# A change to a kernel

A Trainium2 kernel in raw Bass. Each change is traced through the code before it is run; then its result is given, and at the end why.

## The inputs

From the reference program:

~~~python
kernel_name = 'mk_adj_preln_d1_adj_r2_0b76ef'
_drawn_inputs = setup_inputs
def setup_inputs(seed: int=0):
    np.random.seed(seed)
    _w = jnp.asarray
    def _rec_inputs():
        import jax
        import jax.numpy as jnp
        _gk = jax.random.key(seed)
        x = -0.0005207 + 1.001 * jax.random.normal(jax.random.fold_in(_gk, 1), (4096, 128), jnp.float32)
        _w = (1.0 + jnp.arange(4096, dtype=jnp.float32)) ** (-0.5)
        _w = _w / _w.mean()
        _pij = jnp.clip(0.00195312 * _w[:, None] * _w[None, :], 0.0, 1.0)
        _a = jax.random.uniform(jax.random.fold_in(_gk, 2), (4096, 4096)) < _pij
        adj = _a.astype(jnp.int32)
        return (x, adj)
    x, adj = _rec_inputs()
    def _L0_gnn_setup():
        import jax, jax.numpy as jnp
        import numpy as np
        N, IN_DIM, OUT_DIM = (4096, 128, 128)
        NEG_INF = -1000000000.0
        key = jax.random.key(seed)
        k1, k2, k3, k4 = jax.random.split(key, 4)
        X = jax.random.normal(k1, (N, IN_DIM), dtype=jnp.float32)
        A = jax.random.randint(k2, (N, N), 0, 2).astype(jnp.int32)
        W_fc = jax.random.normal(k3, (IN_DIM, OUT_DIM), dtype=jnp.float32) * (1.0 / np.sqrt(IN_DIM))
        b_fc = jnp.zeros((OUT_DIM,), dtype=jnp.float32)
        w_att = jax.random.normal(k4, (2 * OUT_DIM,), dtype=jnp.float32) * (1.0 / np.sqrt(2 * OUT_DIM))
        b_att = jnp.zeros((), dtype=jnp.float32)
        return {'X': X, 'A': A, 'W_fc': W_fc, 'b_fc': b_fc, 'w_att': w_att, 'b_att': b_att}
    _L0_gnn_all = _L0_gnn_setup()
    _L0_gnn_in = {k: v for k, v in _L0_gnn_all.items() if k in ('W_fc', 'b_fc', 'w_att', 'b_att')}
    del _L0_gnn_all
    return {'x': x, 'adj': adj, 'L0_gnn_W_fc': _L0_gnn_in['W_fc'], 'L0_gnn_b_fc': _L0_gnn_in['b_fc'], 'L0_gnn_w_att': _L0_gnn_in['w_att'], 'L0_gnn_b_att': _L0_gnn_in['b_att']}
def setup_inputs(seed=0):
    import zlib
    import numpy as np
    out = dict(_drawn_inputs(seed))
    spreads = {'L0_gnn_b_fc': (0.0, 0.1)}
    factors = {}
    for name, (base, spread) in spreads.items():
        noise = np.random.default_rng([zlib.crc32(name.encode()), seed]).standard_normal(out[name].shape)
        drawn = base * np.exp(spread * noise) if base else spread * noise
        out[name] = jnp.asarray(drawn.astype(out[name].dtype))
    for name, factor in factors.items():
        out[name] = (out[name] * factor).astype(out[name].dtype)
    return out
~~~

## The kernel

This version passes the check below. Parts that the changes do not touch are left out, as marked.

~~~python
from contextlib import ExitStack
import concourse.bass as bass
from concourse import mybir
P = 128
BLOCK = 512
ALU = mybir.AluOpType
ACT = mybir.ActivationFunctionType
BF16 = mybir.dt.bfloat16
F32 = mybir.dt.float32
F32R = mybir.dt.float32r
I32 = mybir.dt.int32
AX_X = mybir.AxisListType.X
# ... lines 13 to 19 stand in the diff
HIGH_BITS = -4096
# ... lines 21 to 27 stand in the diff
STAGES = [(0, 4), (4, 8), (8, 16), (16, 32)]
SPANS = [(0, 8), (8, 16), (16, 32)]
def units_of(tiles):
    out = []
    for g, step in enumerate(STEPS):
        out += [(g, t, step) for t in range(0, tiles, step)]
    return out
def gnn_kernel(nc, x, adj_0, adj_1, adj_2, adj_3, adj, w_fc, w_fc_t_and_a, b_a_b_att, out):
    N, D = x.shape
    T = N // P
    PER = BLOCK // P
    CHUNKS = T // PER
    STAGE_OF = [next(k for k, (t0, t1) in enumerate(STAGES) if t0 <= t < t1) for t in range(T)]
    adj_g = [adj_0, adj_1, adj_2, adj_3]
    UNITS = units_of(T)
    FIRST = [min(n for n, u in enumerate(UNITS) if u[0] == g) for g in range(len(GROUPS))]
    COUNT = [sum(u[0] == g for u in UNITS) for g in range(len(GROUPS))]
# ... lines 45 to 50 stand in the diff
        return next(i for i, (t0, t1) in enumerate(SPLITS) if t0 <= t < t1)
    BLOCKS = WIDE_ROWS // PER
    COLS = [step * GROUPS[g][1] * P for g, _, step in UNITS]
# ... lines 54 to 66 stand in the diff
        def sb(name, shape, dt):
            return ctx.enter_context(nc.sbuf_tensor(name, shape, dt))
        def sem(name):
            return ctx.enter_context(nc.semaphore(name))
        ring = sb("ring", [P, RING, 8 * BLOCK], I32)
        mask = sb("mask", [P, MASKS, 4 * BLOCK], F32R)
        mask_16 = mask[:].rearrange("p m n -> p (m n)").bitcast(BF16).rearrange("p (m n two) -> p m n two", m=MASKS, two=2)
        x_sb = sb("x_sb", [P, T, D], F32)
        relu = sb("relu", [P, T, D], F32)
        features = sb("features", [P, T, 2, D + 1], F32R)
# ... lines 77 to 83 stand in the diff
        turned_sums = den_rows[:]
        w_cols = sb("w_cols", [P, T, 32], BF16)
        pick = sb("pick", [P, 4], F32)
        half_steep = sb("half_steep", [P, 1], F32)
        w_sb = sb("w_sb", [P, D], F32)
# ... lines 89 to 96 left out
        b_row = lines[:, 0:D]
        a_row = lines[:, D:3 * D].rearrange("p (c d) -> p c d", c=2)
# ... lines 99 to 106 stand in the diff
        var = sb("var", [P, T], F32)
        rstd = sb("rstd", [P, T], F32)
# ... lines 109 to 112 left out
        d_raw = sb("d_raw", [P, T], F32)
        w_j = sb("w_j", [P, T], F32)
        w_rest = sb("w_rest", [P, T], F32)
# ... lines 116 to 124 stand in the diff
        ab_prod = a_wide[:]
        b_logits = sb("b_logits", [P, 2], F32)
        v_square = sb("v_square", [P, 1], F32)
        fits = sb("fits", [P, 2], F32)
        flag = sb("flag", [P, 1], I32)
        wide = ring[:].rearrange("p r n -> p (r n)")[:, 0:4 * N].rearrange("p (b j) -> p b j", j=N)
        gen_adj = wide[:, 0, :]
        gen_d = wide[:, 1, :].bitcast(F32)
        gen_score = wide[:, 2, :].bitcast(F32)
# ... lines 134 to 140 stand in the diff
        gen_inv_sum = sb("gen_inv_sum", [P, 1], F32)
        d_scratch = nc.dram_tensor("d_scratch", [P, T], F32)
        bank = ctx.enter_context(nc.psum_tensor("bank", [P, 8, BLOCK], F32))
# ... lines 144 to 151 stand in the diff
        w_T_and_a_landed = sem("w_T_and_a_landed")
        w_landed = sem("w_landed")
# ... lines 154 to 156 left out
        pair_landed = [sem(f"pair_landed{c}") for c in range(RING)]
# ... lines 158 to 176 left out
        w_ready = sem("w_ready")
# ... lines 178 to 187 left out
        sums_copied = sem("sums_copied")
        fours_done = sem("fours_done")
        units_done = sem("units_done")
        row_sums_done = sem("row_sums_done")
# ... lines 192 to 204 stand in the diff
        den_read = sem("den_read")
        products_done = sem("products_done")
        results_ready = sem("results_ready")
# ... lines 208 to 215 stand in the diff
        out_stored = sem("out_stored")
        gen_d_ready = sem("gen_d_ready")
# ... lines 218 to 236 left out
        def unit_landed(engine, n):
            pair = n // 2
            if pair == 0:
# ... lines 240 to 245 stand in the diff
            before = n - MASKS
            if before < 0:
                return
            if UNITS[before][0] == 0:
                engine.wait_ge(fours_done, before // 4 + 1)
            elif closes(before):
                engine.wait_ge(row_sums_done, rows_before(UNITS[before][0] + 1))
            else:
                engine.wait_ge(units_done, sum(UNITS[m][0] > 0 and not closes(m) for m in range(before + 1)))
        block = ctx.enter_context(nc.Block())
        @block.sync
        def _(sp):
            def slot_free(pair):
                after = 2 * (pair - RING) + 2
                sp.wait_ge(masks_ready, after)
                if shared_before(after) > 0:
                    sp.wait_ge(shares_ready, shared_before(after))
            def load_x(k):
                tiles = slice(*STAGES[k])
                sp.dma_start(x_sb[:, tiles, :], x_v[:, tiles, :]).then_inc(x_landed[k], 16)
            load_x(0)
            load_x(1)
            for i in range(2):
                half = slice(i * 4 * BLOCK, (i + 1) * 4 * BLOCK)
                sp.dma_start(ring[:, 0, half], adj_g[0][0][:, half]).then_inc(first_landed[i], 16)
            load_x(2)
            for pair in range(1, LAST_PAIR):
                g, t0, step = UNITS[2 * pair]
# ... lines 274 to 280 stand in the diff
            sp.dma_start(ring[:, LAST_PAIR % RING, 0:4 * BLOCK], adj_g[LAST_GROUP][3][:, 0:4 * BLOCK]).then_inc(next_to_last_landed, 16)
            for i in range(PER):
                cols = slice((PER + i) * BLOCK, (PER + i + 1) * BLOCK)
                sp.dma_start(ring[:, LAST_PAIR % RING, cols], adj_g[LAST_GROUP][3][:, cols]).then_inc(last_landed[i], 16)
            for k in range((T - PER) // PER):
                if k < BLOCKS:
                    sp.wait_ge(results_ready, k + 1)
                else:
                    sp.wait_ge(row_products_read, (1, 3, 4)[k - BLOCKS])
                rows = slice(k * PER, (k + 1) * PER)
                sp.dma_start(out_v[:, rows, :], x_sb[:, rows, :]).then_inc(out_stored, 16)
            for m in range(1, PER, 2):
                row = T - PER + m
                sp.wait_ge(last_results_ready, m + 1)
                sp.dma_start(out_v[:, row, :], x_sb[:, row, :]).then_inc(out_stored, 16)
            sp.wait_ge(path_chosen, 1)
            general = sp.value_load(flag[0:1, 0:1], min_val=0, max_val=1)
            with sp.If(general != 0):
                sp.wait_ge(gen_d_ready, 1)
                sp.dma_start(d_scratch.ap(), d_logit[:]).then_inc(gen_d_stored, 16)
                sp.wait_ge(gen_d_stored, 16)
                sp.dma_start(gen_d, d_scratch.ap().rearrange("p t -> (p t)").partition_broadcast(P)).then_inc(gen_d_landed, 16)
                sp.wait_ge(out_stored, 16 * ((T - PER) // PER + PER))
                with sp.Fori(0, T) as s:
                    sp.wait_ge(gen_tile_free, s + 1)
                    sp.dma_start(gen_adj, adj_v[:, bass.ds(s, 1), :].rearrange("p o j -> p (o j)")).then_inc(gen_rows_landed, 16)
                    sp.dma_start(gen_x[:], x_v[:, bass.ds(s, 1), :].rearrange("p o d -> p (o d)")).then_inc(gen_rows_landed, 16)
                    sp.wait_ge(gen_result_ready, s + 1)
                    sp.dma_start(out_v[:, bass.ds(s, 1), :].rearrange("p o d -> p (o d)"), gen_x[:]).then_inc(gen_out_stored, 16)
                    sp.wait_ge(gen_out_stored, s * 16 + 16)
                    sp.sem_inc(gen_tile_free, 1)
            sp.end_ifs()
        @block.gpsimd
        def _(pool):
            nc.gpsimd.memset(ones_row[:], 1.0).then_inc(ones_ready, 1)
            nc.gpsimd.memset(half_steep[:], -0.5 * STEEP).then_inc(half_steep_ready, 1)
            nc.gpsimd.memset(ident[:], 0.0).then_inc(cleared, 1)
# ... lines 318 to 328 left out
            for k, (t0, t1) in enumerate(STAGES):
                tiles = slice(t0, t1)
                pool.wait_ge(w_ready, k + 1)
                nc.gpsimd.tensor_copy(w_cols[:, tiles, 0], w_j[:, tiles]).then_inc(pool_chain, 1)
                pool.wait_ge(pool_chain, 3 * k + 1)
                nc.gpsimd.tensor_tensor(w_rest[:, tiles], w_j[:, tiles], w_cols[:, tiles, 0], ALU.subtract).then_inc(pool_chain, 1)
# ... lines 335 to 339 left out
            nc.gpsimd.partition_all_reduce(neg_min_all[:], neg_min[:], P, RMAX).then_inc(neg_min_all_ready, 1)
        @block.scalar
        def _(act):
            act.dma_start(w_T_and_a[:], w_fc_t_and_a).then_inc(w_T_and_a_landed, 16)
            act.dma_start(line[:], b_a_b_att.unsqueeze(0)).then_inc(line_landed, 16)
            act.dma_start(w_sb[:], w_fc).then_inc(w_landed, 16)
            def weigh(u):
                t0, t1 = SPLITS[u]
# ... lines 348 to 353 left out
            def take_high(u):
                t0, t1 = SPLITS[u]
                act.wait_ge(high_bits_ready, u + 1)
                nc.scalar.copy(features[:, t0:t1, 0, 0:D],
                               high_bits[:, u % 2, 0:(t1 - t0) * D].bitcast(F32).rearrange("p (t d) -> p t d", d=D)).then_inc(high_ready, 1)
            def relu_tiles(t0, t1):
                for t in range(t0, t1):
                    nc.scalar.activation(relu[:, t, :], x_sb[:, t, :], ACT.Relu, bias=neg_mean[:, t:t + 1]).then_inc(relu_ready, 1)
            LATE = SPANS[1][0]
            def late_means(t0, t1):
                if t0 in (SPANS[1][0], SPANS[2][0]):
                    act.wait_ge(x_landed[STAGE_OF[t0]], 16)
                for t in range(t0, t1):
                    nc.scalar.activation(features[:, t, 1, 0:D], x_sb[:, t, :], ACT.Copy, scale=-1.0 / D,
                                         accum_out=neg_mean[:, t:t + 1]).then_inc(late_means_ready, 1)
            def late_squares(t0, t1):
                for t in range(t0, t1):
                    act.wait_ge(late_means_ready, t - LATE + 1)
                    nc.scalar.activation(features[:, t, 0, 0:D], x_sb[:, t, :], ACT.Square, bias=neg_mean[:, t:t + 1],
                                         accum_out=var[:, t:t + 1]).then_inc(squares_ready, 1)
# ... lines 374 to 380 stand in the diff
            nc.scalar.copy(v_rows[:].rearrange("p c d -> p (c d)"), ps_v).then_inc(v_rows_ready, 1)
            relu_tiles(4, 8)
# ... lines 383 to 400 left out
            nc.scalar.copy(lines[:], ps_lines).then_inc(lines_ready, 1)
# ... lines 402 to 419 left out
            def share(n):
                begin, cols = n % 2 * COLS[n], COLS[n]
# ... lines 422 to 424 left out
                nc.scalar.activation(mask[:, n % MASKS, cols - part:cols], ring[:, n // 2 % RING, begin + cols - part:begin + cols],
                                     ACT.Sigmoid, bias=half_steep[:], scale=STEEP).then_inc(shares_ready, 1)
            def copy_row_sums(g):
                if g == 1:
                    act.wait_ge(products_done, BLOCKS)
                else:
                    act.wait_ge(turned, 2 * (g - 1))
                for b in range(GROUPS[g][1]):
                    act.wait_ge(row_sums_done, rows_before(g) + b + 1)
                    nc.scalar.copy(sums[:, b, :], bank[:, BANKS[g][b], 0:WIDE]).then_inc(row_sums_copied, 1)
            def copy_turned(k, tiles):
                act.wait_ge(turned, k + 1)
                if k == 0:
# ... lines 438 to 452 stand in the diff
                        copy_row_sums(g - 1)
                share(n)
                if (g, local) in ((2, 7), (3, 3)):
                    copy_turned(2 * (g - 2), 4)
# ... lines 457 to 474 stand in the diff
                with act.Fori(0, T) as s:
                    act.wait_ge(gen_scores_ready, s + 1)
                    nc.scalar.activation(gen_prob, gen_score, ACT.Exp, bias=gen_neg_max[:],
                                         accum_out=gen_sum[:]).then_inc(gen_probs_ready, 1)
                    for k in range(CHUNKS):
                        act.wait_ge(gen_transposed, s * CHUNKS + k + 1)
                        if k >= 2:
                            act.wait_ge(gen_products, s * CHUNKS + k - 1)
                        nc.scalar.copy(weighted[:, k % 2, :], ps_transposed[k % 2]).then_inc(gen_probs_T_ready, 1)
# ... lines 484 to 489 stand in the diff
            def link(ins):
                chain[0] += 1
                ins.then_inc(vector_chain, 1)
                dve.wait_ge(vector_chain, chain[0])
            def mask_unit(n):
                begin = n % 2 * COLS[n]
                cols = COLS[n] - share_of(n)
# ... lines 497 to 500 left out
            def mask_quarter(n, i):
# ... lines 502 to 504 left out
                cols = slice(i * BLOCK, (i + 1) * BLOCK)
# ... lines 506 to 525 left out
            def deviations(k, between):
                tiles = slice(*SPANS[k])
                def step(ins, i):
# ... lines 529 to 569 left out
            def scores(k, last_dot=None):
# ... lines 571 to 573 left out
                nc.vector.tensor_tensor(d_raw[:, tiles], d_dot[:, tiles], rstd[:, tiles], ALU.mult).then_inc(d_ready, 1)
            def row_weights(k):
                tiles = slice(*STAGES[k])
                dve.wait_ge(w_ready, k + 1)
                nc.vector.tensor_tensor(w_over_std[:, tiles], w_j[:, tiles], rstd[:, tiles], ALU.mult).then_inc(w_over_std_ready, 1)
            def split(u):
                t0, t1 = SPLITS[u]
                cols = (t1 - t0) * D
# ... lines 582 to 587 left out
                nc.vector.tensor_tensor(features[:, t0:t1, 1, 0:D], weighted[:, u % 2, 0:cols].rearrange("p (t d) -> p t d", d=D),
                                        high_bits[:, u % 2, 0:cols].bitcast(F32).rearrange("p (t d) -> p t d", d=D),
                                        ALU.subtract).then_inc(low_ready, 1)
            def inverse_of(g):
                r0, width = GROUPS[g]
                rows = slice(r0, r0 + width)
                if g == 0:
# ... lines 595 to 622 stand in the diff
                                                          op0=ALU.mult, op1=ALU.add)
# ... lines 624 to 636 stand in the diff
            for t in range(0, 8):
                last = stats_of(t)
            link(last)
# ... lines 640 to 646 stand in the diff
            mask_quarter(0, 2)
            mask_quarter(0, 3)
# ... lines 649 to 686 left out
            for n in range(20, LAST):
                g = UNITS[n][0]
                local = n - FIRST[g]
                mask_unit(n)
                if n == 20:
                    nc.vector.tensor_reduce(neg_min[:], d_raw[:], AX_X, ALU.min, negate=True).then_inc(neg_min_ready, 1)
                if n == 20:
                    dve.wait_ge(lines_ready, 1)
                if n == 21:
                    for i in range(2):
                        last = nc.vector.tensor_tensor(ab_prod[:, i, :], a_row[:, i, :], b_row, ALU.mult)
                    link(last)
                    link(nc.vector.tensor_reduce(b_logits[:], ab_prod, AX_X, ALU.add))
# ... lines 700 to 736 stand in the diff
                        add_parts(range(4))
                    if local == 3:
                        add_parts((4, 5))
                    if local == 10:
                        piece_result(0)
                    if local == 13:
# ... lines 743 to 749 stand in the diff
                                                     ALU.add, ALU.subtract))
                        link(nc.vector.tensor_scalar(v_square[:], v_square[:], -HALF_NORM, -HALF_NORM, ALU.mult, ALU.add))
                        link(nc.vector.tensor_tensor(fits[:, 1:2], fits[:, 1:2], v_square[:], ALU.add))
                        link(nc.vector.scalar_tensor_tensor(out=fits[:, 0:1], in0=fits[:, 1:2], scalar=LOWEST_SCORE,
                                                            in1=fits[:, 0:1], op0=ALU.is_ge, op1=ALU.mult))
                        nc.vector.tensor_scalar(flag[:], fits[:, 0:1], 0.0, None, ALU.is_equal).then_inc(path_chosen, 1)
                if g == 3:
                    if local == 1:
# ... lines 758 to 760 left out
                    if local == 5:
                        piece_result(2)
                    if local == 6:
                        piece_result(3)
            mask_free(dve, LAST)
            for i in range(PER):
                cols = slice(i * BLOCK, (i + 1) * BLOCK)
                dve.wait_ge(last_landed[i], 16)
                far = slice((PER + i) * BLOCK, (PER + i + 1) * BLOCK)
# ... lines 770 to 783 stand in the diff
            with dve.If(general != 0):
                dve.wait_ge(last_results_ready, PER)
                nc.vector.tensor_scalar(d_logit[:], d_raw[:], b_logits[:, 1:2], None, ALU.add).then_inc(gen_d_ready, 1)
                for t in range(T):
                    last = nc.vector.tensor_scalar(relu[:, t, :], relu[:, t, :], rstd[:, t:t + 1], None, ALU.mult)
# ... lines 789 to 795 left out
                nc.vector.tensor_scalar(s_logit[:], s_logit[:], b_logits[:, 0:1], None, ALU.add).then_inc(gen_setup, 1)
# ... lines 797 to 799 left out
                with dve.Fori(0, T) as s:
                    dve.wait_ge(gen_rows_landed, s * 32 + 32)
                    nc.vector.tensor_scalar(gen_score, gen_d, s_logit[:, bass.ds(s, 1)], b_att_col,
                                            ALU.add, ALU.add).then_inc(gen_chain, 1)
                    dve.wait_ge(gen_chain, s * 6 + 1)
                    nc.vector.scalar_tensor_tensor(out=gen_prob, in0=gen_adj, scalar=0.0, in1=gen_score,
                                                   op0=ALU.is_gt, op1=ALU.mult).then_inc(gen_chain, 1)
# ... lines 807 to 809 left out
                    nc.vector.scalar_tensor_tensor(out=gen_score, in0=gen_score, scalar=-NEG_INF, in1=gen_prob,
                                                   op0=ALU.mult, op1=ALU.add).then_inc(gen_chain, 1)
                    dve.wait_ge(gen_chain, s * 6 + 4)
                    nc.vector.tensor_tensor(gen_x[:], gen_x[:], b_row, ALU.add).then_inc(gen_chain, 1)
# ... lines 814 to 818 left out
                    nc.vector.scalar_tensor_tensor(out=gen_x[:], in0=ps_gen, scalar=gen_inv_sum[:], in1=gen_x[:],
                                                   op0=ALU.mult, op1=ALU.add).then_inc(gen_result_ready, 1)
            dve.end_ifs()
        @block.tensor
        def _(pe):
# ... lines 824 to 830 left out
            def masks_of(n):
                if n < LAST:
                    pe.wait_ge(masks_ready, n + 1)
                if n in SHARED:
                    pe.wait_ge(shares_ready, shared_before(n + 1))
# ... lines 836 to 850 left out
            def bank_free(g, b):
                of = BANKS[g][b]
                if g > 1:
                    pe.wait_ge(row_sums_copied, rows_before(g - 1) + BANKS[g - 1].index(of) + 1)
                elif of < BLOCKS:
                    pe.wait_ge(sums_copied, of + 1)
                elif of == DEN_BANK:
                    pe.wait_ge(den_rows_ready, 1)
            def row_sum_of(n, i, b):
                g, t0, _ = UNITS[n]
                t = t0 + i
                if t == 0:
                    bank_free(g, b)
                at = (i * GROUPS[g][1] + b) * P
                last = nc.tensor.matmul(bank[:, BANKS[g][b], 0:WIDE], mask[:, n % MASKS, at:at + P],
                                        features[:, t, :, :].rearrange("p h d -> p (h d)"), start=(t == 0), stop=(t == T - 1))
                if t == T - 1:
                    last.then_inc(row_sums_done, 1)
                return last
            def by_tiles(n):
                g, _, step = UNITS[n]
                masks_of(n)
                for i in range(step):
# ... lines 874 to 889 stand in the diff
                    pe.wait_ge(lines_ready, 1)
                for n in range(first, first + 4):
                    t = UNITS[n][1]
                    for q in range(BLOCKS):
                        last = nc.tensor.matmul(bank[32 * q:32 * q + 32, DEN_BANK, :], w_cols[:, t, :],
                                                mask_16[:, n % MASKS, q * BLOCK:(q + 1) * BLOCK, 1],
                                                start=(t == 0), stop=(t == T - 1), tile_position=(0, 32 * q))
                last.then_inc(fours_done, 1)
            def den_columns():
                pe.wait_ge(den_rows_ready, 1)
                for m in range(PER):
                    last = nc.tensor.matmul(bank[:, SMALL_BANK, m * BLOCKS:(m + 1) * BLOCKS], den_rows[:, m * P:(m + 1) * P], pick[:],
                                            start=True, stop=True)
# ... lines 903 to 912 stand in the diff
                pe.wait_ge(parts_added, k + 1)
                if k == 0:
                    pe.wait_ge(results_ready, BLOCKS)
                else:
                    pe.wait_ge(turned_ready, k)
                first = 4 if k % 2 else 0
                for m in range(2 if k % 2 else 4):
                    last = nc.tensor.transpose(bank[:, OUT_BANK, m * P:(m + 1) * P], sums[:, first + m, 0:D], ident[:])
                last.then_inc(turned, 1)
# ... lines 922 to 928 stand in the diff
                    last = nc.tensor.matmul(bank[:, SMALL_BANK, m * D:(m + 1) * D], turned_sums[:, m * P:(m + 1) * P], w_sb[:],
                                            start=True, stop=True)
                last.then_inc(row_products_done, 1)
            for n in range(0, LAST - 1, 2):
# ... lines 933 to 943 stand in the diff
                if g == 0 and n == 30:
                    pe.wait_ge(w_parts_ready, 1)
                    pe.wait_ge(constants_ready, 1)
                    pe.wait_ge(w_landed, 16)
# ... lines 948 to 961 stand in the diff
                    if local in (6, 10):
                        row_products((local - 6) // 4)
                if g == 3:
                    if local == 0:
                        turn(2)
                    if local == 2:
                        row_products(2)
                        turn(3)
                    if local == 4:
                        row_products(3)
            by_tiles(LAST - 1)
            for i in range(PER):
                pe.wait_ge(last_masks_ready, i + 1)
                for b in range(PER):
# ... lines 976 to 994 stand in the diff
                with pe.Fori(0, T) as s:
# ... lines 996 to 998 left out
                    for k in range(CHUNKS + 1):
                        if k < CHUNKS:
                            if k >= 2:
                                pe.wait_ge(gen_probs_T_ready, s * CHUNKS + k - 1)
# ... lines 1003 to 1006 left out
                        if k >= 1:
                            j = k - 1
                            pe.wait_ge(gen_probs_T_ready, s * CHUNKS + j + 1)
# ... lines 1010 to 1014 left out
                    nc.tensor.matmul(ps_gen, gen_sums_T, w_sb[:], start=True, stop=True).then_inc(gen_out_in_psum, 1)
            pe.end_ifs()
def kernel(x, adj, L0_gnn_W_fc, L0_gnn_b_fc, L0_gnn_w_att, L0_gnn_b_att):
# ... lines 1018 to 1024 left out
    tiles = n // P
    adj_t = adj.reshape(P, tiles, P, tiles).transpose(3, 2, 1, 0).reshape(tiles, P, n)
    parts = {}
    for g, (r0, width) in enumerate(GROUPS):
        step = 2 * STEPS[g]
# ... lines 1030 to 1037 left out
    ins = [nc.dram_tensor(k, v.shape, mybir.dt.from_np(v.dtype), kind="ExternalInput").ap() for k, v in arrays.items()]
# ... lines 1039 to 1041 left out
~~~

## The check

Each version is built for the chip and then run in the instruction-level simulator with its race detector on. The run must end, and the outputs must be finite and agree with the reference within bounds. A version can fail by a data race, a semaphore race, a deadlock, NaN or inf, wrong values, a read of memory that it has not written, or a refusal by the build. The simulator fills memory that was never written with NaN and refuses most reads of bytes that still belong to an earlier tile. The race detector takes semaphore waits and drains, with what follows from them, as order. Queue order serves between TensorE's matmuls and transposes, except in the row-tile case below; on another engine it does not order a compute instruction's write after an earlier compute instruction's read, whatever the distance. It also counts as data races, when nothing orders them, two engines on one PSUM bank and 32-partition quadrant, reads included; two matmuls from different row tiles of one tiling mode into one bank and quadrant; and two Pool instructions in which different Q7 cores both read or both write the same 16 partitions, the cores being counted from each operand's start partition. A wait on an engine's compute instruction covers its earlier compute instructions. Most reads of SBUF or PSUM bytes last written under another tensor's name are refused, padding included.

## Change 1, to the kernel above

~~~diff
--- before.py
+++ after.py
@@ -13,7 +13,8 @@
 RMAX = bass.bass_isa.ReduceOp.max
 NEG_INF = -1.0e9
 EPS = 1.0e-5
-TINY = 1.0e-30
+SHIFT = 40.0
+LEAST = 2.0 ** -80
 MAX_SPREAD = 60.0
 LOWEST_SCORE = -9.0e8
 HALF_NORM = 5.7
@@ -21,7 +22,8 @@
 STEEP = 1000.0
 WIDE_ROWS = 16
 GROUPS = [(0, 16), (16, 6), (22, 6), (28, 4)]
-BANKS = [None, [6, 0, 1, 2, 3, 4], [6, 0, 1, 2, 3, 4], [0, 1, 2, 3]]
+BANKS = [None, [6, 0, 1, 2, 3, 4], [6, 0, 1, 2, 3, 4], [6, 0, 1, 2]]
+TURN_BANKS = [3, 4, 5, 7]
 RING = 4
 MASKS = 6
 STEPS = [1, 2, 2, 4]
@@ -45,6 +47,7 @@
     LAST = len(UNITS) - 1
     LAST_PAIR = LAST // 2
     LAST_GROUP = len(GROUPS) - 1
+    SINGLES = [FIRST[LAST_GROUP] // 2 - 1, FIRST[LAST_GROUP] // 2]
     SPLITS = [(0, 1), (1, 2), (2, 4)] + [(t, t + PER) for t in range(PER, T, PER)]
     assert D == P and all(c % 4 == 0 for c in COUNT)
     def split_of(t):
@@ -54,13 +57,14 @@
     WIDE = 2 * (D + 1)
     SHARED = [n for n, u in enumerate(UNITS) if 20 <= n < LAST and n - FIRST[u[0]] >= (4 if u[0] < 3 else 2)]
     def share_of(n):
-        return 0 if n not in SHARED else BLOCK if UNITS[n][0] == 0 else 2 * BLOCK
+        return BLOCK if n in SHARED else 0
     def shared_before(n):
         return sum(m < n for m in SHARED)
     def local_of(n):
         return n - FIRST[UNITS[n][0]]
     def closes(n):
-        return 0 < UNITS[n][0] < LAST_GROUP and local_of(n) >= COUNT[UNITS[n][0]] - 2
+        g = UNITS[n][0]
+        return 0 < g < LAST_GROUP and local_of(n) >= COUNT[g] - (1 if n // 2 in SINGLES else 2)
     def rows_before(g):
         return GROUPS[g][0] - WIDE_ROWS
     with ExitStack() as ctx:
@@ -77,7 +81,7 @@
         weighted = sb("weighted", [P, 2, PER * D], F32)
         high_bits = sb("high_bits", [P, 2, PER * D], I32)
         row_sum = weighted[:, 0, :].rearrange("p (t d) -> p t d", t=PER)
-        ones_over_n = weighted[:, 1, 0:P]
+        ones_over_n = weighted[:, 1, 0:4]
         sums_T = sb("sums_T", [P, 4, BLOCK], F32)
         sums = sums_T[:].rearrange("p b n -> p (b n)")[:, 0:6 * WIDE].rearrange("p (b n) -> p b n", n=WIDE)
         den_rows = sb("den_rows", [P, BLOCK], F32)
@@ -99,8 +103,7 @@
         b_att_col = lines[:, 3 * D:3 * D + 1]
         ident = sb("ident", [P, P], F32)
         ones_row = sb("ones_row", [1, P], F32)
-        mean_wide = sb("mean_wide", [P, P], F32)
-        mean_H = sb("mean_H", [P, D], F32)
+        least_mean = sb("least_mean", [P, 1], F32)
         stats = sb("stats", [P, T, 6], F32)
         neg_mean = sb("neg_mean", [P, T], F32)
         mean_diff = sb("mean_diff", [P, T], F32)
@@ -116,9 +119,8 @@
         w_bits = sb("w_bits", [P, T], I32)
         w_over_std = sb("w_over_std", [P, T], F32)
         dst_square = sb("dst_square", [P, 1], F32)
-        minus_bound = sb("minus_bound", [P, 1], F32)
+        shift_minus_bound = sb("shift_minus_bound", [P, 1], F32)
         den = sb("den", [P, T], F32)
-        is_empty = sb("is_empty", [P, T], F32)
         inv_den = sb("inv_den", [P, T], F32)
         neg_min = sb("neg_min", [P, 1], F32)
         neg_min_all = sb("neg_min_all", [P, 1], F32)
@@ -134,7 +136,7 @@
         gen_prob = wide[:, 3, :].bitcast(F32)
         d_logit = sb("d_logit", [P, T], F32)
         s_logit = sb("s_logit", [P, T], F32)
-        gen_x = mean_wide
+        gen_x = sb("gen_x", [P, D], F32)
         gen_sums_T = sums_T[:, 0, 0:P]
         gen_neg_max = sb("gen_neg_max", [P, 1], F32)
         gen_sum = sb("gen_sum", [P, 1], F32)
@@ -144,8 +146,7 @@
         DEN_BANK, OUT_BANK, SMALL_BANK = 4, 5, 7
         ps_v = bank[:, 5, 0:2 * D]
         ps_lines = bank[:, 6, 0:3 * D + 1]
-        ps_mean = bank[:, 7, P:2 * P]
-        ps_mean_H = bank[:, 7, 2 * P:3 * P]
+        ps_mean = bank[:, 7, P:P + 4]
         ps_transposed = [bank[:, i, :] for i in range(2)]
         ps_gen_sums = bank[:, 2, 0:P]
         ps_gen = bank[:, 3, 0:D]
@@ -192,13 +193,10 @@
         row_sums_copied = sem("row_sums_copied")
         w_parts_ready = sem("w_parts_ready")
         parts_added = sem("parts_added")
-        last_sums_copied = sem("last_sums_copied")
-        last_sum_moved = sem("last_sum_moved")
         turned = sem("turned")
         turned_ready = sem("turned_ready")
         row_products_done = sem("row_products_done")
         row_products_read = sem("row_products_read")
-        mean_H_ready = sem("mean_H_ready")
         bias_added = sem("bias_added")
         den_rows_ready = sem("den_rows_ready")
         den_in_psum = sem("den_in_psum")
@@ -208,8 +206,10 @@
         last_results_ready = sem("last_results_ready")
         row_sum_ready = sem("row_sum_ready")
         mean_in_psum = sem("mean_in_psum")
-        mean_wide_ready = sem("mean_wide_ready")
-        mean_H_in_psum = sem("mean_H_in_psum")
+        least_mean_ready = sem("least_mean_ready")
+        turn_landed = [sem(f"turn_landed{i}") for i in range(2)]
+        low_copied = sem("low_copied")
+        last_parts_added = sem("last_parts_added")
         neg_min_ready = sem("neg_min_ready")
         neg_min_all_ready = sem("neg_min_all_ready")
         path_chosen = sem("path_chosen")
@@ -240,6 +240,8 @@
                 engine.wait_ge(first_landed[n], 16)
             elif n == LAST - 1:
                 engine.wait_ge(next_to_last_landed, 16)
+            elif pair in SINGLES and n % 2 == 0:
+                engine.wait_ge(turn_landed[SINGLES.index(pair)], 16)
             else:
                 engine.wait_ge(pair_landed[pair % RING], 16 * (pair // RING + (pair % RING > 0)))
         def mask_free(engine, n):
@@ -274,7 +276,13 @@
                 cols = 2 * COLS[2 * pair]
                 if pair >= RING:
                     slot_free(pair)
-                sp.dma_start(ring[:, pair % RING, 0:cols], adj_g[g][t0 // (2 * step)]).then_inc(pair_landed[pair % RING], 16)
+                if pair in SINGLES:
+                    half = cols // 2
+                    sp.dma_start(ring[:, pair % RING, 0:half], adj_g[g][t0 // (2 * step)][:, 0:half]).then_inc(turn_landed[SINGLES.index(pair)], 16)
+                    sp.dma_start(ring[:, pair % RING, half:cols],
+                                 adj_g[g][t0 // (2 * step)][:, half:cols]).then_inc(pair_landed[pair % RING], 16)
+                else:
+                    sp.dma_start(ring[:, pair % RING, 0:cols], adj_g[g][t0 // (2 * step)]).then_inc(pair_landed[pair % RING], 16)
                 if pair == 2:
                     load_x(3)
             slot_free(LAST_PAIR)
@@ -374,7 +382,7 @@
             def row_weights_of(k):
                 tiles = slice(*STAGES[k])
                 act.wait_ge(d_ready, k + 1)
-                nc.scalar.activation(w_j[:, tiles], d_raw[:, tiles], ACT.Exp, bias=minus_bound[:]).then_inc(w_ready, 1)
+                nc.scalar.activation(w_j[:, tiles], d_raw[:, tiles], ACT.Exp, bias=shift_minus_bound[:]).then_inc(w_ready, 1)
             act.wait_ge(means_ready, 1)
             relu_tiles(0, 4)
             act.wait_ge(v_in_psum, 1)
@@ -438,15 +446,19 @@
                     act.wait_ge(den_in_psum, 1)
                 else:
                     act.wait_ge(row_products_done, k)
-                nc.scalar.copy(turned_sums[:, 0:tiles * P], bank[:, OUT_BANK, 0:tiles * P]).then_inc(turned_ready, 1)
+                nc.scalar.activation(turned_sums[:, 0:tiles * P], bank[:, OUT_BANK, 0:tiles * P], ACT.Identity,
+                                     bias=least_mean[:]).then_inc(turned_ready, 1)
             act.wait_ge(half_steep_ready, 1)
             for n in SHARED:
                 g, local = UNITS[n][0], local_of(n)
                 if g > 0 and n == SHARED[shared_before(FIRST[g])]:
                     if g == 1:
+                        act.wait_ge(mean_in_psum, 1)
+                        nc.scalar.activation(least_mean[:], ps_mean[:, 0:1], ACT.Copy, scale=LEAST).then_inc(least_mean_ready, 1)
+                        act.wait_ge(least_mean_ready, 1)
                         for b in range(BLOCKS):
                             act.wait_ge(sums_done, b + 1)
-                            nc.scalar.copy(sums_T[:, b, :], bank[:, b, :]).then_inc(sums_copied, 1)
+                            nc.scalar.activation(sums_T[:, b, :], bank[:, b, :], ACT.Identity, bias=least_mean[:]).then_inc(sums_copied, 1)
                         act.wait_ge(fours_done, COUNT[0] // 4)
                         nc.scalar.copy(den_rows[:], bank[:, DEN_BANK, :]).then_inc(den_rows_ready, 1)
                     else:
@@ -457,18 +469,18 @@
                 if (g, local) in ((2, 11), (3, 5)):
                     copy_turned(2 * (g - 2) + 1, 2)
             act.wait_ge(turned, 4)
-            for b in range(PER - 1):
+            for b in range(PER):
                 act.wait_ge(row_sums_done, rows_before(LAST_GROUP) + b + 1)
-                nc.scalar.copy(sums[:, b, :], bank[:, BANKS[LAST_GROUP][b], 0:WIDE]).then_inc(last_sums_copied, 1)
+                nc.scalar.copy(sums[:, b, D:WIDE], bank[:, BANKS[LAST_GROUP][b], D:WIDE]).then_inc(low_copied, 1)
             act.wait_ge(row_products_done, 4)
             for m in range(PER):
                 act.wait_ge(turned, 4 + m + 1)
-                nc.scalar.copy(turned_sums[:, m * P:(m + 1) * P], bank[:, DEN_BANK + m, 0:P]).then_inc(turned_ready, 1)
+                nc.scalar.activation(turned_sums[:, m * P:(m + 1) * P], bank[:, TURN_BANKS[m], 0:P], ACT.Identity,
+                                     bias=least_mean[:]).then_inc(turned_ready, 1)
             for m in range(0, PER, 2):
                 row = T - PER + m
                 act.wait_ge(last_results_ready, m + 1)
                 act.dma_start(out_v[:, row, :], x_sb[:, row, :]).then_inc(out_stored, 16)
-            act.wait_ge(out_stored, 16 * ((T - PER) // PER + PER))
             act.wait_ge(path_chosen, 1)
             general = act.value_load(flag[0:1, 0:1], min_val=0, max_val=1)
             with act.If(general != 0):
@@ -484,6 +496,7 @@
                     act.wait_ge(gen_products, s * CHUNKS + CHUNKS)
                     nc.scalar.copy(gen_sums_T, ps_gen_sums).then_inc(gen_sums_T_ready, 1)
             act.end_ifs()
+            act.wait_ge(out_stored, 16 * ((T - PER) // PER + PER))
         @block.vector
         def _(dve):
             chain = [0]
@@ -595,28 +608,20 @@
                     dve.wait_ge(den_in_psum, 1)
                     sums_of_weights = bank[:, SMALL_BANK, 0:width].rearrange("p (m b) -> p b m", b=BLOCKS)
                     to = den[:, rows].rearrange("p (b m) -> p b m", b=BLOCKS)
-                    link(nc.vector.tensor_copy(to, sums_of_weights))
+                    nc.vector.tensor_copy(to, sums_of_weights).then_inc(den_read, 1)
+                    dve.wait_ge(den_read, 1)
                 else:
                     if g < LAST_GROUP:
                         dve.wait_ge(row_sums_copied, rows_before(g + 1))
-                    else:
-                        dve.wait_ge(last_sums_copied, PER - 1)
-                        dve.wait_ge(last_sum_moved, 1)
                     link(nc.vector.tensor_tensor(den[:, rows], sums[:, 0:width, D], sums[:, 0:width, WIDE - 1], ALU.add))
-                nc.vector.tensor_scalar(is_empty[:, rows], den[:, rows], 0.0, None, ALU.is_equal)
-                link(nc.vector.tensor_scalar(inv_den[:, rows], den[:, rows], TINY, None, ALU.max))
+                link(nc.vector.tensor_scalar(inv_den[:, rows], den[:, rows], LEAST, None, ALU.max))
                 link(nc.vector.reciprocal(inv_den[:, rows], inv_den[:, rows]))
             def add_parts(tiles):
                 for b in tiles:
                     last = nc.vector.tensor_tensor(sums[:, b, 0:D], sums[:, b, 0:D], sums[:, b, D + 1:WIDE - 1], ALU.add)
                 last.then_inc(parts_added, 1)
-            def means_into(rows):
-                dve.wait_ge(bias_added, (rows[-1] // PER) + 1)
-                for row in rows:
-                    last = nc.vector.scalar_tensor_tensor(out=x_sb[:, row, :], in0=mean_H[:], scalar=is_empty[:, row:row + 1],
-                                                          in1=x_sb[:, row, :], op0=ALU.mult, op1=ALU.add)
-                return last
             def products_into(rows, in_bank):
+                dve.wait_ge(bias_added, rows[-1] // PER + 1)
                 for m, row in enumerate(rows):
                     last = nc.vector.scalar_tensor_tensor(out=x_sb[:, row, :], in0=bank[:, in_bank, m * D:(m + 1) * D],
                                                           scalar=inv_den[:, row:row + 1], in1=x_sb[:, row, :],
@@ -624,13 +629,11 @@
                 return last
             def block_result(k):
                 rows = range(k * PER, (k + 1) * PER)
-                link(means_into(rows))
                 dve.wait_ge(products_done, k + 1)
-                products_into(rows, OUT_BANK).then_inc(results_ready, 1)
+                products_into(rows, (OUT_BANK, SMALL_BANK)[k % 2]).then_inc(results_ready, 1)
             def piece_result(k):
                 r0 = GROUPS[1 + k // 2][0] + (4 if k % 2 else 0)
                 rows = range(r0, r0 + (2 if k % 2 else 4))
-                link(means_into(rows))
                 dve.wait_ge(row_products_done, k + 1)
                 products_into(rows, SMALL_BANK).then_inc(row_products_read, 1)
             dve.wait_ge(x_landed[0], 16)
@@ -640,7 +643,7 @@
             link(sum_of_halves())
             negative_mean().then_inc(means_ready, 1)
             deviations(0, between_0)
-            nc.vector.tensor_scalar(minus_bound[:], dst_square[:], -HALF_NORM, -HALF_NORM, ALU.mult, ALU.add)
+            nc.vector.tensor_scalar(shift_minus_bound[:], dst_square[:], -HALF_NORM, SHIFT - HALF_NORM, ALU.mult, ALU.add)
             scores(0)
             mask_quarter(0, 1)
             row_weights(0)
@@ -700,37 +703,31 @@
                 if n == 22:
                     link(nc.vector.tensor_tensor(product, v_rows[:, 0, :], v_rows[:, 0, :], ALU.mult))
                     link(nc.vector.tensor_reduce(v_square[:], product, AX_X, ALU.add))
-                for c in {20: [0, 1], 21: [2], 22: [3], 52: [4], 53: [5], 54: [6], 55: [7]}.get(n, []):
+                for c in {32: [0], 33: [1], 34: [2], 35: [3], 52: [4], 53: [5], 54: [6], 55: [7]}.get(n, []):
                     rows = x_sb[:, c * PER:(c + 1) * PER, :]
                     nc.vector.tensor_tensor(rows, rows, b_row.unsqueeze(1).to_broadcast([P, PER, D]), ALU.add).then_inc(bias_added, 1)
                 if n == 22:
                     link(nc.vector.tensor_scalar(w_bits[:], w_j[:].bitcast(I32), HIGH_BITS, None, ALU.bitwise_and))
                     nc.vector.tensor_copy(features[:, :, 0, D], w_bits[:].bitcast(F32))
                     nc.vector.tensor_tensor(features[:, :, 1, D], w_j[:], w_bits[:].bitcast(F32), ALU.subtract).then_inc(w_parts_ready, 1)
-                if n in range(23, 23 + CHUNKS):
+                if n in range(22, 22 + CHUNKS):
                     for i in range(PER):
-                        t = (n - 23) * PER + i
-                        if n == 23:
+                        t = (n - 22) * PER + i
+                        if n == 22:
                             last = nc.vector.tensor_scalar(row_sum[:, i, :], relu[:, t, :], rstd[:, t:t + 1], None, ALU.mult)
                         else:
                             last = nc.vector.scalar_tensor_tensor(out=row_sum[:, i, :], in0=relu[:, t, :], scalar=rstd[:, t:t + 1],
                                                                   in1=row_sum[:, i, :], op0=ALU.mult, op1=ALU.add)
                     link(last)
-                if n == 31:
+                if n == 30:
                     nc.vector.memset(ones_over_n, 1.0 / N)
                     link(nc.vector.tensor_tensor(row_sum[:, 0:2, :], row_sum[:, 0:2, :], row_sum[:, 2:4, :], ALU.add))
                     nc.vector.tensor_tensor(row_sum[:, 0, :], row_sum[:, 0, :], row_sum[:, 1, :], ALU.add).then_inc(row_sum_ready, 1)
                 if g == 1:
-                    if local == 4:
-                        dve.wait_ge(mean_in_psum, 1)
-                        nc.vector.tensor_copy(mean_wide[:], ps_mean).then_inc(mean_wide_ready, 1)
-                    if local == 7:
-                        dve.wait_ge(mean_H_in_psum, 1)
-                        nc.vector.tensor_copy(mean_H[:], ps_mean_H).then_inc(mean_H_ready, 1)
-                        dve.wait_ge(mean_H_ready, 1)
+                    if local == 5:
                         inverse_of(0)
-                    if local in (8, 10, 12, 14):
-                        block_result((local - 8) // 2)
+                    if local in (7, 9, 11, 13):
+                        block_result((local - 7) // 2)
                 if g == 2:
                     if local == 2:
                         inverse_of(1)
@@ -743,7 +740,7 @@
                         piece_result(1)
                     if local == 11:
                         dve.wait_ge(neg_min_all_ready, 1)
-                        link(nc.vector.tensor_scalar(fits[:, 0:1], neg_min_all[:], minus_bound[:], MAX_SPREAD,
+                        link(nc.vector.tensor_scalar(fits[:, 0:1], neg_min_all[:], shift_minus_bound[:], MAX_SPREAD - SHIFT,
                                                      ALU.subtract, ALU.is_le))
                         link(nc.vector.tensor_tensor(fits[:, 1:2], b_logits[:, 0:1], b_logits[:, 1:2], ALU.add))
                         link(nc.vector.tensor_scalar(fits[:, 1:2], fits[:, 1:2], b_att_col, neg_min_all[:],
@@ -770,14 +767,16 @@
                 nc.vector.tensor_scalar(mask[:, LAST % MASKS, cols], ring[:, LAST_PAIR % RING, far], 0.0, None,
                                         ALU.is_gt).then_inc(last_masks_ready, 1)
             dve.wait_ge(turned, 4)
-            dve.wait_ge(row_sums_done, T - WIDE_ROWS)
-            nc.vector.tensor_copy(sums[:, PER - 1, :], bank[:, BANKS[LAST_GROUP][PER - 1], 0:WIDE]).then_inc(last_sum_moved, 1)
+            for b in range(PER):
+                dve.wait_ge(low_copied, b + 1)
+                nc.vector.tensor_tensor(sums[:, b, 0:D], bank[:, BANKS[LAST_GROUP][b], 0:D], sums[:, b, D + 1:WIDE - 1],
+                                        ALU.add).then_inc(last_parts_added, 1)
             inverse_of(LAST_GROUP)
+            dve.wait_ge(bias_added, CHUNKS)
             rows = range(T - PER, T)
-            link(means_into(rows))
             for m, row in enumerate(rows):
                 dve.wait_ge(row_products_done, 4 + m + 1)
-                nc.vector.scalar_tensor_tensor(out=x_sb[:, row, :], in0=bank[:, m, 0:D], scalar=inv_den[:, row:row + 1],
+                nc.vector.scalar_tensor_tensor(out=x_sb[:, row, :], in0=bank[:, BANKS[LAST_GROUP][m], 0:D], scalar=inv_den[:, row:row + 1],
                                                in1=x_sb[:, row, :], op0=ALU.mult, op1=ALU.add).then_inc(last_results_ready, 1)
             dve.wait_ge(path_chosen, 1)
             general = dve.value_load(flag[0:1, 0:1], min_val=0, max_val=1)
@@ -874,16 +873,16 @@
                     for b in range(GROUPS[g][1]):
                         last = row_sum_of(n, i, b)
                 last.then_inc(units_done, 1)
-            def by_rows(n):
-                g, _, step = UNITS[n]
-                masks_of(n)
-                masks_of(n + 1)
+            def by_rows(units):
+                g, _, step = UNITS[units[0]]
+                for n in units:
+                    masks_of(n)
                 for b in range(GROUPS[g][1]):
-                    for m in (n, n + 1):
+                    for n in units:
                         for i in range(step):
-                            last = row_sum_of(m, i, b)
-                if not closes(n):
-                    last.then_inc(units_done, 2)
+                            last = row_sum_of(n, i, b)
+                if not closes(units[-1]):
+                    last.then_inc(units_done, len(units))
             def denominators(first):
                 pe.wait_ge(w_cols_ready, STAGE_OF[UNITS[first][1] + 3] + 1)
                 if first == 0:
@@ -903,10 +902,12 @@
                 last.then_inc(den_in_psum, 1)
             def products(k):
                 pe.wait_ge(sums_copied, k + 1)
-                if k >= 1:
-                    pe.wait_ge(results_ready, k)
+                if k == 1:
+                    pe.wait_ge(den_read, 1)
+                if k >= 2:
+                    pe.wait_ge(results_ready, k - 1)
                 for m in range(PER):
-                    last = nc.tensor.matmul(bank[:, OUT_BANK, m * D:(m + 1) * D], sums_T[:, k, m * P:(m + 1) * P], w_sb[:],
+                    last = nc.tensor.matmul(bank[:, (OUT_BANK, SMALL_BANK)[k % 2], m * D:(m + 1) * D], sums_T[:, k, m * P:(m + 1) * P], w_sb[:],
                                             start=True, stop=True)
                 last.then_inc(products_done, 1)
             def turn(k):
@@ -922,7 +923,7 @@
             def row_products(k):
                 pe.wait_ge(turned_ready, k + 1)
                 if k == 0:
-                    pe.wait_ge(mean_H_ready, 1)
+                    pe.wait_ge(results_ready, BLOCKS)
                 else:
                     pe.wait_ge(row_products_read, k)
                 for m in range(2 if k % 2 else 4):
@@ -933,11 +934,17 @@
                 g, local = UNITS[n][0], local_of(n)
                 if g == 0:
                     block_sums(n)
+                    if n == FIRST[1] - 2:
+                        pe.wait_ge(row_sum_ready, 1)
+                        nc.tensor.matmul(ps_mean, row_sum[:, 0, :], ones_over_n, start=True, stop=True).then_inc(mean_in_psum, 1)
                     block_sums(n + 1)
                     if n % 4 == 2:
                         denominators(n - 2)
-                elif local == 0 or closes(n):
-                    by_rows(n)
+                elif g < LAST_GROUP and (local == 0 or closes(n)):
+                    by_rows([n, n + 1])
+                elif closes(n + 1):
+                    by_tiles(n)
+                    by_rows([n + 1])
                 else:
                     by_tiles(n)
                     by_tiles(n + 1)
@@ -948,14 +955,8 @@
                 if g == 1:
                     if local == 0:
                         den_columns()
-                    if local == 2:
-                        pe.wait_ge(row_sum_ready, 1)
-                        nc.tensor.matmul(ps_mean, row_sum[:, 0, :], ones_over_n, start=True, stop=True).then_inc(mean_in_psum, 1)
-                    if local == 4:
-                        pe.wait_ge(mean_wide_ready, 1)
-                        nc.tensor.matmul(ps_mean_H, mean_wide[:], w_sb[:], start=True, stop=True).then_inc(mean_H_in_psum, 1)
-                    if local in (6, 8, 10, 12):
-                        products((local - 6) // 2)
+                    if local in (4, 6, 8, 10):
+                        products((local - 4) // 2)
                 if g == 2:
                     if local in (4, 8):
                         turn((local - 4) // 4)
@@ -976,19 +977,17 @@
                     row_sum_of(LAST, i, b)
             pe.wait_ge(turned_ready, 4)
             pe.wait_ge(row_products_read, 4)
-            pe.wait_ge(row_sums_copied, rows_before(LAST_GROUP))
+            def last_product(m):
+                pe.wait_ge(turned_ready, 4 + m + 1)
+                nc.tensor.matmul(bank[:, BANKS[LAST_GROUP][m], 0:D], turned_sums[:, m * P:(m + 1) * P], w_sb[:],
+                                 start=True, stop=True).then_inc(row_products_done, 1)
             for m in range(PER):
-                if m < PER - 1:
-                    pe.wait_ge(last_sums_copied, m + 1)
-                else:
-                    pe.wait_ge(last_sum_moved, 1)
-                nc.tensor.matmul(bank[:, DEN_BANK + m, 0:P], sums[:, m, 0:D], ident[:], start=True, stop=False)
-                nc.tensor.matmul(bank[:, DEN_BANK + m, 0:P], sums[:, m, D + 1:WIDE - 1], ident[:],
-                                 start=False, stop=True).then_inc(turned, 1)
-            for m in range(PER):
-                pe.wait_ge(turned_ready, 4 + m + 1)
-                nc.tensor.matmul(bank[:, m, 0:D], turned_sums[:, m * P:(m + 1) * P], w_sb[:],
-                                 start=True, stop=True).then_inc(row_products_done, 1)
+                pe.wait_ge(last_parts_added, m + 1)
+                nc.tensor.transpose(bank[:, TURN_BANKS[m], 0:P], sums[:, m, 0:D], ident[:]).then_inc(turned, 1)
+                if m >= 2:
+                    last_product(m - 2)
+            for m in range(PER - 2, PER):
+                last_product(m)
             pe.wait_ge(path_chosen, 1)
             general = pe.value_load(flag[0:1, 0:1], min_val=0, max_val=1)
             with pe.If(general != 0):
~~~

### Trace

1. Hunks in order.
- Constants: `TINY` gives way to `SHIFT = 40.0` and `LEAST = 2.0 ** -80`.
- `BANKS[3]` becomes `[6, 0, 1, 2]`, with new `TURN_BANKS = [3, 4, 5, 7]`.
- `SINGLES`, `share_of` (512 everywhere) and `closes` change.
- `ones_over_n` shrinks to 4 columns. `mean_wide`, `mean_H` and `is_empty` go. `least_mean` comes. `gen_x` gets its own tensor.
- `ps_mean` is bank 7, columns 128:132.
- Semaphores: `turn_landed`, `low_copied`, `last_parts_added` and `least_mean_ready` come; the mean_H and last_sum ones go.
- `unit_landed` and SP split two pairs into halves.
- ACT: Exp bias shifted, copies become Identity plus `least_mean`, the tail copies only `D:WIDE`, and the `out_stored` wait moves past the If.
- DVE: `inverse_of`, `products_into`, bias and row_sum schedules, fits, tail add.
- PE: `by_rows(units)`, two product banks, mean matmul at n=30, tail transposes.

2. Units. Group 0 is n 0..31, g1 32..47, g2 48..63, g3 64..71. LAST=71 and LAST_PAIR=35. `SINGLES` = [31, 32], units 62..65. `closes` holds for 46, 47 and 63; unit 62 has local 14 < 15.

3. Do the DMA counts still fit? Pair 31 is slot 3. Its second half increments `pair_landed[3]`, giving pairs 3,7,..,31 = 8 increments = 128, and unit 63 waits 16*(7+1)=128. Pair 32, slot 0: pairs 4..32 = 8 increments, and the wait is 16*8=128. Even units 62 and 64 wait `turn_landed[0]` and `turn_landed[1]` at 16. Unit 62 reads ring columns 0:1536, which is half of 3072. Unit 64 reads 0:2048 of 4096. Pair 33 waits 144 with 9 increments. Pair 35 reuses slot 3 only after `masks_ready` 64, which implies both halves were waited for.

4. Do the `units_done` counts agree? Iteration 32 adds 2, 34..44 add 12 (total 14), and 46 adds none. Iteration 48 adds 2, and 50..60 add 12 (28). Iteration 62 takes `elif closes(n + 1)`: `by_tiles(62)` adds 1 (29), and `by_rows([63])` adds none. For n=68, before=62 and the formula gives 14+15=29. For n=69, before=63 closes and waits `row_sums_done` 12; unit 63 holds t=31 and ends all six g2 rows. For n=71, before=65 gives 31, which the two `by_tiles` of iteration 64 supply. All counts match.

5. Are the g3 banks free? At t=0 `bank_free(3,b)` finds banks 6,0,1,2 at indices 0..3 of `BANKS[2]`, so it waits `row_sums_copied` 7..10. ACT supplies these before share(66), needing `turned` 2 and row sums 7..12, all issued by PE earlier. No cycle.

6. Mean. DVE row_sum now runs n 22..29, t = 0..31. It writes `weighted[:, 0, :]`, whose earlier readers are DVE splits below n=20. The links at n=21 and n=22 complete those first. `product` at n=22 is defined in unseen lines, but both its writer and its reader are linked before row_sum is written. n=30 writes `ones_over_n` and ends with `row_sum_ready`, which covers the memset. PE at n=30 waits for it after `block_sums(30)`. DVE reaches it having needed only `fours_done` 7, given in iteration 26. No deadlock. The matmul gives [128 features, 4], with out, lhsT and rhs shapes consistent.

7. Who else touches bank 7? ACT reads `ps_mean[:, 0:1]` after `mean_in_psum`, then copies the sums, then increments `den_rows_ready`. `den_columns` waits on that, so its bank 7 write follows the ACT read. Earlier bank 7 use, if any, is in unseen lines. ACT waits `least_mean_ready` before using the bias, as a same-engine scalar operand requires.

8. Is the formula right? `sums_T` has features on partitions, so a [P,1] bias adds LEAST*mean[d]. Turned sums are also feature-major. An empty row has sum 0 and den 0, hence `inv_den` = 1/LEAST and the product is mean·W, the uniform softmax result. For the rest, weights are at least e^(40-60), so 2^-80 is lost in rounding. LEAST is about 8e-25, a normal fp32 value, and 1/LEAST is about 1.2e24. The shift cancels between numerator and denominator; weights stay below e^40 = 2.4e17. The fits test becomes neg_min + bound - 40 <= 20, the same condition as before.

9. Product banks. PE products(0) goes to bank 5 in iteration 36. `sums_copied` covers ACT's older copy out of `ps_v`. products(1) goes to bank 7 in iteration 38 and waits `den_read`, which DVE gives at n=37. Any unseen use of `den_read` cannot be judged. products(2) in iteration 40 waits `results_ready` 1, given at n=39. products(3) in iteration 42 waits 2, given at n=41. DVE block results at 39, 41, 43, 45 need products from iterations 36, 38, 40, 42. Is any mask starved? DVE at n=39 has issued masks through 39, enough for iteration 38; at n=41 enough for iteration 40. No cycle. `row_products(0)` waits `results_ready` 4, so bank 7 has been read.

10. Bias. Adds for chunks 0..3 move to n=32..35, later than before, so x_sb readers stay earlier. Block 0 waits `bias_added` 1 and block 3 waits 4, all given before n=39. Piece 0 (rows 16..19) waits 5, given at n=52. Pieces 2 and 3 wait 7. The tail waits 8.

11. Tail copies. ACT waits `turned` 4, hence `parts_added` 4, before it overwrites `sums[:, b, D:WIDE]`. It reads banks 6,0,1,2 after row sums 13..16. DVE reads bank b only after `low_copied` b+1, when ACT has moved to the next bank. DVE adds one PSUM input and one SBUF input, which is legal. Writing `sums[:, b, 0:D]` follows turn(3) through DVE's own `turned` 4. `inverse_of(3)` reads columns D and WIDE-1 after `low_copied` 4.

12. The removed wait `row_sums_copied` 12: is bank 3 or 4 still being read when the transposes write? PE waits `last_parts_added` m+1, which follows `low_copied`, an ACT instruction after all of copy_row_sums(2). Covered. Bank 5 is released by `turned_ready` 4 and bank 7 by `row_products_read` 4.

13. PE order is T0, T1, T2, L0, T3, L1, L2, L3. L0 waits `turned_ready` 5, which needs `turned` 5, already issued. L(m) overwrites bank 6,0,1,2 after DVE's read of it, through `last_parts_added`, `turned` and `turned_ready`. DVE's result m reads its bank after `row_products_done` 5+m, while PE writes another. `turned_sums` is overwritten after `row_products_done` 4.

14. `out_stored`: SP posts 7+2 and ACT posts 2, giving 11*16=176, as awaited. ACT's stores precede the wait. SBUF use shrinks. Share size 512 is used by DVE through `share_of`; ACT's `part` line is left out.

15. Weighing: no fault was found. The riskiest new access is the tail transpose into banks 3 and 4 without the `row_sums_copied` wait, closed by `pe.wait_ge(last_parts_added, m + 1)`. Next is products(1) in bank 7, closed by `pe.wait_ge(den_read, 1)`. Residual doubt lies in omitted lines. The forecast is that the version passes.

Verdict before the run: it passes the check (chance of passing: 87 in 100).

### Result

The version passed the check. It also gave the right result on a Trainium2 chip.

## Why change 1 passed

A near version deadlocked:

~~~text
DeadlockException: Deadlock detected!
simulate(): machine quiescent with 22 timeline(s) still parked — deadlock:
  The program has branches, so an instruction said to be still to come may never run.
  Core 0: PE is stuck at I-2084 (Matmult, kernel.py:909): den_read (Sem160) is 0 and must be >= 1. Nothing found on this core adds to it.
  Core 0: SP is stuck at I-115 (EventSemaphore, just before kernel.py:285): masks_ready (Sem142) is 42 and must be >= 44. DVE I-1163 (TensorScalarPtr, kernel.py:512) would add 1, but comes 6 instructions after I-1156, where DVE is stuck; 28 more instructions would add to it.
[cut]
~~~

From that version to this one:

~~~diff
--- before.py
+++ after.py
@@ -609,5 +609,6 @@
                     sums_of_weights = bank[:, SMALL_BANK, 0:width].rearrange("p (m b) -> p b m", b=BLOCKS)
                     to = den[:, rows].rearrange("p (b m) -> p b m", b=BLOCKS)
-                    link(nc.vector.tensor_copy(to, sums_of_weights))
+                    nc.vector.tensor_copy(to, sums_of_weights).then_inc(den_read, 1)
+                    dve.wait_ge(den_read, 1)
                 else:
                     if g < LAST_GROUP:
~~~

The tightest new ordering is the second product bank. `products(1)` writes bank 7 (`SMALL_BANK`), where `den_columns` left the weight sums. DVE must copy them out first, so PE waits `pe.wait_ge(den_read, 1)`. Two things must hold: the copy must raise that semaphore, and DVE must reach the copy without needing PE's later work. `nc.vector.tensor_copy(to, sums_of_weights).then_inc(den_read, 1)` gives the first. The copy comes at n=37, while PE waits in iteration 38, after `products(0)` in iteration 36. DVE first needs `products(1)` at n=41, so there is no cycle.

The near version used `link(...)` there, which raises only `vector_chain`. Its message says PE is stuck with `den_read` at 0 and "Nothing found on this core adds to it". `masks_ready` is 42, which is units 0 to 41. That fits DVE likely parked in `block_result(1)` on `products_done` 2, with SP then starved at 44 for pair 25.

The deciding rule comes from the code and the message: a semaphore wait ends only if some instruction raises it. The local `dve.wait_ge(den_read, 1)` keeps the role of `link`, since the Vector engine page says that consecutive ops do not make a read-after-write safe. The chip run of this version was right; the near version on a chip is not run.

The trace in hindsight. The forecast was right. Step 9 decided it: `den_read` is given at n=37, before PE's wait in iteration 38, and DVE's need for `products_done` 2 comes only at n=41. The counts 128, 144, 29, 31, 12 and 176 recount the same. Step 9 left open "Any unseen use of `den_read`"; the near message shows that nothing else raises it. Steps 6, 7 and 14 leaned on left-out lines (`product`, earlier bank 7 use, ACT's `part`), which the pass now covers for the simulator.

To carry over. When a change adds a wait to guard a reused PSUM bank, find the exact instruction that raises that semaphore, and check that its engine reaches it before needing the waiting engine's next result.
